# A change to a kernel

A Trainium2 kernel in raw Bass. Each change is traced through the code before it is run; then its result is given, and at the end why.

## The inputs

From the reference program:

~~~python
kernel_name = 'mk_vit_tower_d1_tok_img1024_r4_765c38'
~~~

The reference program's inputs, by name, type and shape:

~~~text
x: float32 [16, 3, 96, 96]
L0_tok_W: float32 [256, 768]
L0_tok_b: float32 [256]
L0_tok_class_token: float32 [1, 1, 256]
L0_tok_pos_embedding: float32 [1, 37, 256]
L0_attn_Wq: float32 [256, 1024]
L0_attn_bq: float32 [1024]
L0_attn_Wk: float32 [256, 1024]
L0_attn_bk: float32 [1024]
L0_attn_Wv: float32 [256, 1024]
L0_attn_bv: float32 [1024]
L0_attn_Wo: float32 [1024, 256]
L0_attn_bo: float32 [256]
L0_ffn_router_w: float32 [256, 8]
L0_ffn_router_b: float32 [8]
L0_ffn_w1: float32 [8, 256, 1024]
L0_ffn_b1: float32 [8, 1024]
L0_ffn_w2: float32 [8, 1024, 256]
L0_ffn_b2: float32 [8, 256]
~~~

## The kernel

This version passes the check below. Parts that the changes do not touch are left out, as marked.

~~~python
from contextlib import ExitStack
import concourse.bass as bass
from concourse import mybir
IMAGES, CHANNELS, SIDE, PATCH = 16, 3, 96, 16
GRID = SIDE // PATCH
SEQ = GRID * GRID + 1
TOKENS = IMAGES * SEQ
D = 256
DC = D // 128
PATCH_IN = CHANNELS * PATCH * PATCH
PC = PATCH_IN // 128
HEADS, HD = 16, 64
PAIRS = HEADS * HD // 128
EXPERTS, HIDDEN = 8, 1024
HC = HIDDEN // 128
CAP = -(-TOKENS * 5 // (EXPERTS * 4))
SLOTS = EXPERTS * CAP
HALF_SLOTS = SLOTS // 2
EMB_ROWS = SEQ + 2
LOW_ROWS = 64
ALL_ROWS = 112
TILES = [(s, min(128, TOKENS - s)) for s in range(0, TOKENS, 128)]
NT = len(TILES)
PER = 3
AT = [(s, min(PER * SEQ, TOKENS - s)) for s in range(0, TOKENS, PER * SEQ)]
W3 = PER * SEQ
HALF = TOKENS // 2
EPS = 1e-5
BIG = 2.0 ** 126
WARM_UP = 10
# ... lines 31 to 41 stand in the diff
    with ctx:
        def sem(name):
            return ctx.enter_context(nc.semaphore(name))
        arena = ctx.enter_context(nc.sbuf_tensor("arena", [128, 212736 // 4], f32))
# ... lines 46 to 52 left out
        def sb(name, shape, dt, offset=None):
            n_bytes = 2 if dt == bf16 else 4
            for n in shape[1:]:
                n_bytes *= n
            return nc.alloc_sbuf_tensor_at(name, shape, dt, offset=region(n_bytes) if offset is None else offset)
# ... lines 58 to 62 left out
        r_qk = region(4 * 2 * PAIRS * TOKENS)
        r_e = region(4 * 4 * 8 * W3)
        r_lnT = region(4 * DC * TOKENS)
        r_ot = region(4 * PAIRS * TOKENS)
        w_raw = sb("w_raw", [128, 3, DC, 1024], f32, r_own[0])
        w_hi = sb("w_hi", [128, 3, DC, 1024], f32r, r_qkvw)
        wqk_lo = [sb(f"wqk_lo{o}", [128, 2, DC, 512], f32r, r_ot + o * 4 * PAIRS // 2 * TOKENS) for o in range(2)]
        wv_lo = sb("wv_lo", [128, DC, 1024], f32r, r_e)
        lnT_hi = sb("lnT_hi", [128, DC, TOKENS], f32r, r_lnT)
        lnT_lo = sb("lnT_lo", [128, DC, TOKENS], f32r, r_own[0] + 2 * EXPERT_BYTES - 4 * DC * TOKENS)
        b2_sb = sb("b2_sb", [CAP, EXPERTS, D], f32, r_qkvw + EXPERT_BYTES)
        patches_sb = sb("patches_sb", [128, NT, PC, 128], f32, r_patch)
        wT_sb = sb("wT_sb", [128, PC, D], f32, r_patch + 4 * NT * PC * 128)
        split_hi = sb("split_hi", [128, NT - SPLIT, PC, 128], f32r, r_qk)
        split_lo = sb("split_lo", [128, NT - SPLIT, PC, 128], f32r, r_qk + 4 * (NT - SPLIT) * PC * 128)
        wT_hi = sb("wT_hi", [128, PC, D], f32r, r_qk + 8 * (NT - SPLIT) * PC * 128)
        wT_lo = sb("wT_lo", [128, PC, D], f32r, r_qk + 8 * (NT - SPLIT) * PC * 128 + 4 * PC * D)
        v_rows = sb("v_rows", [128, NT, 1024], f32, r_patch)
        v_sb = sb("v_sb", [W3, len(AT), 1024], f32, r_v)
# ... lines 82 to 88 stand in the diff
        x_lo = sb("x_lo", [128, NT, D], f32r, r_e + 4 * NT * D)
        oT_hi = sb("oT_hi", [128, PAIRS, TOKENS], f32r, r_ot)
        oT_lo = sb("oT_lo", [128, PAIRS, TOKENS], f32r, r_own[0])
        wo_hi = sb("wo_hi", [128, PAIRS, D], f32r, r_own[0] + 4 * PAIRS * TOKENS)
# ... lines 93 to 100 stand in the diff
        w1_sb = [sb(f"w1_{e}", [128, DC, HIDDEN], f32, slot_at[e]) for e in range(EXPERTS)]
        w2_sb = [sb(f"w2_{e}", [128, HC, D], f32, slot_at[e] + 4 * DC * HIDDEN) for e in range(EXPERTS)]
        w2_lo = [sb(f"w2_lo{e}", [128, HC, D], f32r, slot_at[e] + 4 * DC * HIDDEN) for e in range(EXPERTS)]
        r_wo = region(4 * PAIRS * D)
        wo_sb = sb("wo_sb", [128, PAIRS, D], f32, r_wo)
        wo_lo = sb("wo_lo", [128, PAIRS, D], f32r, r_wo)
        w2_hi = [sb(f"w2_hi{i}", [128, HC, D], f32r, r) for i, r in enumerate((r_wo, r_e))]
# ... lines 108 to 111 left out
        h_sb = sb("h_sb", [128, NT, D], f32)
        ln_sb = sb("ln_sb", [128, 3, D], f32)
        lnT_sb = sb("lnT_sb", [128, DC, TOKENS], f32, r_lnT)
# ... lines 115 to 146 left out
        gate_parts = sb("gate_parts", [128, NT, PARTS], f32r)
# ... lines 148 to 152 left out
        row_at = sb("row_at", [ROWS, EXPERTS], u32, r_lnT + 128)
        warm = sb("warm", [1, 1], f32)
        zeros_bf = sb("zeros_bf", [128, 512], bf16, r_e)
        slot_gate_hi = sb("slot_gate_hi", [CAP, EXPERTS], f32)
        slot_gate = sb("slot_gate", [CAP, EXPERTS], f32)
        bank = [ctx.enter_context(nc.psum_tensor(f"bank{i}", [128, 512], f32)) for i in range(8)]
        ident = const_sb[:, C_ID:C_ID + 128]
        ones = const_sb[:, C_ONE:C_ONE + 128]
        slot_no = const_sb[:, C_SLOT:C_SLOT + CAP]
# ... lines 162 to 165 left out
        def sems(names):
            return [sem(n) for n in names.split()]
        const_in, ident_in, emb_in, bv_in, bqk_in, wo_in, bo_in, router_in, b1_in, b2_in = sems(
            "const_in ident_in emb_in bv_in bqk_in wo_in bo_in router_in b1_in b2_in")
        wT_in = [sem(f"wT_in{i}") for i in range(2)]
        half_in = [[sem(f"half_in{t}_{i}") for i in range(2)] for t in range(SPLIT)]
        emb_hi_ready, emb_ready, sel_ready, sqrt_table, exp_table = sems("emb_hi_ready emb_ready sel_ready sqrt_table exp_table")
# ... lines 173 to 204 stand in the diff
            "zero_ready w_lo_ready hb_ready norm_ready x_hi_ready x_lo_ready upto_ready w2_hi_ready w2_lo0_ready w2_lo1_ready wo_lo_ready")
        V_BANKS, QK_BANKS, LATE_QK_BANK = [0, 1, 2], [3, 4, 7], 7
        EMBED_BANKS = range(NT)
        E_BANKS = [4, 5]
        WO_BANKS = [7, 7, 0, 7, 3]
        LNT2_BANKS = [1, 5, 1, 5, 5]
# ... lines 211 to 218 stand in the diff
        def out_bank(g):
            return bank[7 if g == 6 else 6]
        def score_bank(g, b):
            return bank[2 * (g % 2) + b]
        GROUPS = [(0, len(AT) - 1)] + [(0, a) for a in range(len(AT) - 1)] + [(1, a) for a in range(len(AT))]
        NG = len(GROUPS)
        QK_UNITS = [(pair, which, half) for pair in range(PAIRS // 2) for which in range(2) for half in range(2)]
        QK_UNITS += [(pair, which, half) for half in range(2) for pair in range(PAIRS // 2, PAIRS) for which in range(2)]
# ... lines 227 to 230 left out
        for s, places in enumerate(LATE_PLACES):
# ... lines 232 to 234 left out
        WO_STEP = NG - 2
# ... lines 236 to 240 left out
        for t, (ts, tn) in enumerate(TILES):
            for a, (s, n) in enumerate(AT):
                lo, hi = max(s, ts), min(s + n, ts + tn)
                whole = lo + max(0, hi - lo) // 16 * 16
# ... lines 245 to 251 stand in the diff
            return LATE_AT.get((step, k))
        block = ctx.enter_context(nc.Block())
        @block.sync
        def _(sp):
            for i in range(2):
                cs = slice(i * PC // 2, (i + 1) * PC // 2)
                for t in range(SPLIT):
                    sp.dma_start(patches_sb[:, t, cs, :], patches[:, t, cs, :]).then_inc(half_in[t][i], 16)
            for t in range(SPLIT, NT):
                sp.dma_start(patches_sb[:, t, :, :], patches[:, t, :, :]).then_inc(patches_in[t], 16)
                if t == SPLIT:
                    sp.dma_start(const_sb[:, 0:C_TRI], consts[:, 0:C_TRI]).then_inc(ident_in, 16)
            sp.dma_start(const_sb[:, C_TRI:C_END], consts[:, C_TRI:C_END]).then_inc(const_in, 16)
            for i, w in ((2, wv), (0, wq), (1, wk)):
                sp.dma_start(w_raw[:, i, :, :], w.rearrange("(c p) n -> p c n", p=128)).then_inc(w_in[i], 16)
                if i == 2:
                    sp.dma_start(bv_sb[:, :], bv.unsqueeze(0).to_broadcast([128, 1024])).then_inc(bv_in, 16)
            sp.dma_start(wo_sb[:, :, :], wo.rearrange("(c p) n -> p c n", p=128)).then_inc(wo_in, 16)
            sp.dma_start(bqk_sb[:, :, :], bqk).then_inc(bqk_in, 16)
            sp.dma_start(bo_sb[:, :], bo.unsqueeze(0).to_broadcast([128, D])).then_inc(bo_in, 16)
            sp.dma_start(rw_sb[:, :, :], rw.rearrange("(c p) n -> p c n", p=128)).then_inc(router_in, 16)
            sp.dma_start(rb_sb[:, :], rb.unsqueeze(0).to_broadcast([128, EXPERTS])).then_inc(router_in, 16)
            sp.dma_start(b1_sb[:, :, :], b1).then_inc(b1_in, 16)
            def load_expert(e):
                sp.dma_start(w1_sb[e][:, :, :], w1[e].rearrange("(c p) n -> p c n", p=128)).then_inc(expert_in[e], 16)
                sp.dma_start(w2_sb[e][:, :, :], w2[e].rearrange("(c p) n -> p c n", p=128)).then_inc(expert_in[e], 16)
            for t, a, first_row, end_row in V_MOVES:
                sp.wait_ge(v_ready, V_ORDER.index((t, 1)) + 1)
                sp.dma_start(v_sb[first_row - AT[a][0]:end_row - AT[a][0], a, :],
                             v_rows[first_row - TILES[t][0]:end_row - TILES[t][0], t, :]).then_inc(v_grouped, 16)
            sp.wait_ge(v_grouped, 16 * len(V_MOVES))
            load_expert(0)
            sp.wait_ge(v_mm, 2 * NT)
            sp.wait_ge(qk_mm, len(QK_UNITS))
            load_expert(1)
            sp.dma_start(b2_sb[:, :, :], b2.unsqueeze(0).to_broadcast([CAP, EXPERTS, D])).then_inc(b2_in, 16)
            sp.wait_ge(pv_mm, NG)
            load_expert(2)
# ... lines 290 to 315 stand in the diff
            pool.memset(top8[:, :, :], 0.0).then_inc(zero_ready, 1)
            pool.memset(first[:, :, :], 0.0).then_inc(zero_ready, 1)
            pool.memset(slot[:, :, :], 0.0).then_inc(zero_ready, 1)
            pool.memset(chosen[:, :, :], 0.0).then_inc(zero_ready, 1)
            for t in range(SPLIT + 1, NT):
                pool.wait_ge(split_hi_ready, t - SPLIT + 1)
                pool.tensor_tensor(split_lo[:, t - SPLIT, :, :], patches_sb[:, t, :, :],
                                   split_hi[:, t - SPLIT, :, :].bitcast(f32), ALU.subtract).then_inc(split_lo_ready, 1)
            for k, (i, c, half) in enumerate(W_PIECES):
# ... lines 325 to 329 left out
                pool.tensor_tensor(lo, w_raw[:, i, c, cols], w_hi[:, i, c, cols].bitcast(f32), ALU.subtract)\
                    .then_inc(w_lo_ready, 1)
            for k in range(WO_PIECES):
                cs = slice(k * PAIRS // WO_PIECES, (k + 1) * PAIRS // WO_PIECES)
                pool.wait_ge(wo_hi_ready, k + 1)
                pool.tensor_tensor(wo_lo[:, cs, :], wo_sb[:, cs, :], wo_hi[:, cs, :].bitcast(f32),
                                   ALU.subtract).then_inc(wo_lo_ready, 1)
            pool.wait_ge(bo_in, 16)
            for t, (s, n) in enumerate(TILES):
                pool.wait_ge(h_ready, t + 1)
                pool.tensor_tensor(h_sb[0:n, t, :], h_sb[0:n, t, :], bo_sb[0:n, :], ALU.add).then_inc(hb_ready, 1)
# ... lines 341 to 347 left out
            def low_x(t):
                n = TILES[t][1]
                pool.wait_ge(x_hi_ready, t + 1)
                pool.tensor_tensor(x_lo[0:n, t, :], ln_sb[0:n, (NT + t) % 3, :], x_hi[0:n, t, :].bitcast(f32),
                                   ALU.subtract).then_inc(x_lo_ready, 1)
            def sum_chosen(t):
# ... lines 354 to 357 left out
                else:
                    pool.wait_ge(upto_ready, t)
                    pool.tensor_tensor(chosen_upto[:, t, :], chosen_upto[:, t - 1, :], chosen[:, t, :],
                                       ALU.add).then_inc(upto_ready, 1)
# ... lines 362 to 370 left out
            def low_w2(e):
                cs = slice(HC // 2, HC)
                pool.wait_ge(w2_hi_ready, 2 * e + 2)
                pool.tensor_tensor(w2_lo[e][:, cs, :], w2_sb[e][:, cs, :], w2_hi[e % 2][:, cs, :].bitcast(f32),
                                   ALU.subtract).then_inc(w2_lo1_ready, 1)
            def add_y(e):
# ... lines 377 to 386 stand in the diff
            low_w2(1)
# ... lines 388 to 393 stand in the diff
                cs = slice(i * PC // 2, (i + 1) * PC // 2)
                act.dma_start(wT_sb[:, cs, :], wT[:, cs, :]).then_inc(wT_in[i], 16)
            act.dma_start(emb_sb[:, :], emb).then_inc(emb_in, 16)
            act.wait_ge(zeros_ready, 1)
            act.activation(warm[:, :], zeros_bf[0:1, 0:1], ACT.Sqrt).then_inc(sqrt_table, 1)
            def std_of(i):
                n = TILES[i % NT][1]
                act.wait_ge(mv_ready, i + 1)
                act.activation(std[0:n, i:i + 1], mean_var[0:n, i, 1:2], ACT.Sqrt, bias=eps[0:n, :]).then_inc(std_ready, 1)
            def copy_lnT(i):
                s, n = TILES[i % NT]
                act.wait_ge(ln_T, i + 1)
                src = lnT_bank(i)[:, 0:D].rearrange("p (c n) -> p c n", c=DC)[:, :, 0:n]
                if i < NT:
                    act.activation(lnT_hi[:, :, s:s + n], src, ACT.Copy).then_inc(lnT_hi_ready, 1)
                else:
                    act.activation(lnT_sb[:, :, s:s + n], src, ACT.Copy).then_inc(lnT_ready, 1)
            def weight_high(k):
# ... lines 412 to 414 left out
                act.activation(w_hi[:, i, c, cols], w_raw[:, i, c, cols], ACT.Copy).then_inc(w_hi_ready, 1)
            act.wait_ge(emb_in, 16)
            act.activation(sel_r[:, :].rearrange("p (i s) -> p i s", i=IMAGES),
                           emb_sb[:, D:D + SEQ].unsqueeze(1).to_broadcast([ALL_ROWS, IMAGES, SEQ]), ACT.Copy).then_inc(sel_ready, 1)
            def copy_h(t):
                n = TILES[t][1]
                act.wait_ge(ln_ready, t + 1)
                act.activation(h_sb[0:n, t, :], bank[EMBED_BANKS[t]][0:n, 0:D], ACT.Copy).then_inc(h_ready, 1)
            def high_patches(t):
                act.wait_ge(patches_in[t], 16)
                act.activation(split_hi[:, t - SPLIT, :, :], patches_sb[:, t, :, :], ACT.Copy).then_inc(split_hi_ready, 1)
# ... lines 426 to 451 left out
            act.activation(maskR[:, :, :], const_sb[:, C_MR:C_MR + W3].unsqueeze(1).to_broadcast([128, 4, W3]),
                           ACT.Copy).then_inc(bf_ready, 1)
            act.activation(maskL[:, :], const_sb[:, C_ML:C_ML + W3], ACT.Copy).then_inc(bf_ready, 1)
            act.activation(ones_bf[:, :], ones, ACT.Copy).then_inc(bf_ready, 1)
            act.activation(upto_bf[:, :], const_sb[:, C_TRI:C_TRI + 128], ACT.Copy).then_inc(bf_ready, 1)
            act.activation(gate_parts[:, :, 2 * EXPERTS:PARTS], token_no, ACT.Copy).then_inc(token_no_ready, 1)
# ... lines 458 to 461 left out
            for u in range(EARLY):
                pair, which, half = QK_UNITS[u]
                act.wait_ge(qk_mm, u + 1)
                act.activation((qT_sb, kT_sb)[which][:, pair, half * HALF:(half + 1) * HALF],
                               bank[QK_BANKS[u % 3]][:, 0:HALF], ACT.Identity,
                               bias=bqk_sb[:, which, pair:pair + 1]).then_inc(qk0_ready, 1)
            def exps(g, b):
# ... lines 469 to 472 left out
                for j in range(4):
                    act.activation(e_sb[0:n, g % 2, b, j, 0:n], score_bank(g, b)[0:n, j * W3:j * W3 + n], ACT.Exp,
                                   bias=neg_max[0:n, g % 2, b, j:j + 1],
                                   accum_out=row_sum[0:n, g % 2, b, j:j + 1]).then_inc(exp_ready, 1)
            def copy_oT(g):
# ... lines 478 to 480 left out
                act.activation(oT_hi[:, 4 * o:4 * o + 4, s:s + n],
                               out_bank(g)[:, 0:4 * W3].rearrange("p (j n) -> p j n", j=4)[:, :, 0:n],
                               ACT.Copy).then_inc(oT_ready, 1)
# ... lines 484 to 490 left out
            def high_x(t):
                n = TILES[t][1]
                act.wait_ge(ln_ready, NT + t + 1)
                act.activation(x_hi[0:n, t, :], ln_sb[0:n, (NT + t) % 3, :], ACT.Copy).then_inc(x_hi_ready, 1)
            def copy_logits(t):
                n = TILES[t][1]
                act.wait_ge(top_at_ready, t + 1)
                act.activation(logits[0:n, t, :], bank[ROUTER_BANKS[t]][0:n, LOGIT_COLS], ACT.Copy).then_inc(logits_ready, 1)
# ... lines 499 to 507 left out
            act.wait_ge(e_T, 2 * NG)
# ... lines 509 to 517 left out
            def high_w2(e, halves=(0, 1)):
# ... lines 519 to 522 left out
                    act.wait_ge(dispatch_mm, 2 * NT)
                    act.wait_ge(x_lo_ready, NT)
                else:
                    act.wait_ge(down_mm, e - 1)
# ... lines 527 to 535 stand in the diff
            copy_lnT(NT + 4)
            copy_logits(3)
            act.activation(warm[:, :], eps[0:1, :], ACT.Exp).then_inc(exp_table, 1)
            copy_logits(4)
            act.wait_ge(shifted_ready, 1)
            act.activation(gate_exp[:, :, :], shifted[:, :, :], ACT.Exp).then_inc(gate_exp_ready, 1)
            act.wait_ge(b1_in, 16)
            act.activation(warm[:, :], b1_sb[0:1, 0, 0:1], ACT.Gelu).then_inc(gelu_table, 1)
            for half in range(2):
                act.wait_ge(dispatch_mm, 2 * NT - 1 + half)
                act.activation(xe_sb[:, 0, 4 * half:4 * half + 4, :],
                               bank[XE_BANKS[0][half]][:, 0:HALF_SLOTS].rearrange("p (e c) -> p e c", e=4),
# ... lines 548 to 554 stand in the diff
                    act.wait_ge(slot_gate_ready, 1)
                act.activation(b2_sb[:, e, :], b2_sb[:, e, :], ACT.Copy, scale=slot_gate[:, e:e + 1])\
                   .then_inc(b2_gated, 1)
            for e in range(EXPERTS):
                for q in range(2):
                    act.wait_ge(up_mm, 2 * e + q + 1)
                    if e >= 1:
                        act.wait_ge(hidden_ready, 2 * (e - 1) + q + 1)
                    else:
                        act.wait_ge(xe0_ready, q + 1)
                    for k in range(4):
# ... lines 566 to 583 stand in the diff
                    high_w2(e + 1)
# ... lines 585 to 593 stand in the diff
                t = i % NT
                n = TILES[t][1]
                src = bank[EMBED_BANKS[t]][0:n, 0:D] if i < NT else h_sb[0:n, t, :]
                dve.bn_stats(stats[0:n, i, :], src).then_inc(stats_ready, 1)
                dve.wait_ge(stats_ready, i + 1)
                dve.bn_aggr(mean_var[0:n, i, :], stats[0:n, i, :]).then_inc(mv_ready, 1)
            def normalise(i):
                t = i % NT
                n = TILES[t][1]
                dve.wait_ge(std_ready, i + 1)
# ... lines 604 to 610 left out
                dve.tensor_scalar(ln_sb[0:n, i % 3, :], src, mean_var[0:n, i, 0:1],
                                  rstd[0:n, i:i + 1], ALU.subtract, ALU.mult).then_inc(ln_ready, 1)
            def lnT_low(t):
                s, n = TILES[t]
                dve.wait_ge(lnT_hi_ready, t + 1)
                dve.tensor_tensor(lnT_lo[:, :, s:s + n],
                                  lnT_bank(t)[:, 0:D].rearrange("p (c n) -> p c n", c=DC)[:, :, 0:n],
                                  lnT_hi[:, :, s:s + n].bitcast(f32), ALU.subtract).then_inc(lnT_lo_ready, 1)
# ... lines 619 to 629 left out
            dve.tensor_tensor(emb_parts[LOW_ROWS:ALL_ROWS, :], emb_sb[LOW_ROWS:ALL_ROWS, 0:D],
                              emb_parts[LOW_ROWS:ALL_ROWS, :].bitcast(f32), ALU.subtract).then_inc(emb_ready, 1)
            dve.wait_ge(split_hi_ready, 1)
            dve.tensor_tensor(split_lo[:, 0, :, :], patches_sb[:, SPLIT, :, :], split_hi[:, 0, :, :].bitcast(f32),
                              ALU.subtract).then_inc(split_lo0_ready, 1)
# ... lines 635 to 642 left out
            for u, (t, half) in enumerate(V_ORDER):
                n = TILES[t][1]
                dve.wait_ge(v_mm, u + 1)
                dve.tensor_tensor(v_rows[0:n, t, half * 512:(half + 1) * 512], bank[V_BANKS[u % 3]][0:n, :],
                                  bv_sb[0:n, half * 512:(half + 1) * 512], ALU.add).then_inc(v_ready, 1)
# ... lines 648 to 654 left out
            def row_max(g, b):
                n = AT[GROUPS[g][1]][1]
                dve.wait_ge(scores_mm, 2 * g + b + 1)
                if g >= 2:
                    dve.wait_ge(exp_ready, 8 * (g - 2) + 4 * (b + 1))
# ... lines 660 to 671 left out
            def inverse_sums(g, b):
                n = AT[GROUPS[g][1]][1]
                dve.wait_ge(exp_ready, 8 * g + 4 * (b + 1))
# ... lines 675 to 677 left out
            def low_oT(g):
                o, a = GROUPS[g]
                s, n = AT[a]
                dve.wait_ge(oT_ready, g + 1)
                dve.tensor_tensor(oT_lo[:, 4 * o:4 * o + 4, s:s + n],
                                  out_bank(g)[:, 0:4 * W3].rearrange("p (j n) -> p j n", j=4)[:, :, 0:n],
                                  oT_hi[:, 4 * o:4 * o + 4, s:s + n].bitcast(f32), ALU.subtract).then_inc(oT_lo_ready, 1)
            def late_qk(u):
                if u is not None:
                    pair, which, half = QK_UNITS[u]
                    dve.wait_ge(qk_mm, u + 1)
                    dve.tensor_scalar((qT_sb, kT_sb)[which][:, pair, half * HALF:(half + 1) * HALF],
                                      late_bank(u - EARLY)[:, 0:HALF], bqk_sb[:, which, pair:pair + 1], None,
                                      ALU.add).then_inc(qk1_ready, 1)
            def split_bias():
# ... lines 693 to 696 left out
                dve.tensor_tensor(rb_low[:, 0, :], rb_sb[:, :], rb_high[:, 0, :], ALU.subtract).then_inc(rb_low_ready, 1)
# ... lines 698 to 700 left out
                dve.tensor_tensor(rb_low[:, 1, :], rb_low[:, 0, :], rb_high[:, 1, :], ALU.subtract).then_inc(rb_low_ready, 1)
# ... lines 702 to 773 left out
            def choose(t):
# ... lines 775 to 784 left out
                dve.scalar_tensor_tensor(chosen[0:n, t, :], expert_no[0:n, :], top_at[0:n, t, 1:2],
                                         first[0:n, t, :], ALU.is_equal, ALU.add).then_inc(chosen_ready, 1)
# ... lines 787 to 816 left out
            dve.tensor_tensor(shifted[:, :, :], logits[:, :, :], top8[:, :, 0:1].to_broadcast([128, NT, EXPERTS]),
                              ALU.subtract).then_inc(shifted_ready, 1)
            place(4)
            dve.wait_ge(gate_exp_ready, 1)
            dve.tensor_reduce(gate_sum[:, :], gate_exp[:, :, :], AX.X, ALU.add).then_inc(gate_sum_ready, 1)
# ... lines 822 to 827 left out
            dve.tensor_copy(gate_parts[:, :, 0:EXPERTS], gates[:, :, :]).then_inc(gate_hi_ready, 1)
            dve.wait_ge(gate_hi_ready, 1)
            dve.tensor_tensor(gate_parts[:, :, EXPERTS:2 * EXPERTS], gates[:, :, :],
                              gate_parts[:, :, 0:EXPERTS].bitcast(f32), ALU.subtract).then_inc(gate_lo_ready, 1)
# ... lines 832 to 836 left out
            def slot_gates():
                dve.wait_ge(gate_T, 1)
                picked = bank[GATE_BANKS[0]][0:CAP, 0:EXPERTS * PARTS]
                dve.tensor_copy(slot_gate_hi[:, :], picked[:, 0::PARTS + 1]).then_inc(slot_gate_hi_ready, 1)
                dve.tensor_copy(token_low[:, :], picked[:, 2 * EXPERTS::PARTS]).then_inc(token_low_ready, 1)
# ... lines 842 to 855 left out
                dve.tensor_copy(row_at[0:CAP, :], row_found[:, :]).then_inc(row_at_ready, 1)
            def split_hidden(e):
                for q in range(2):
                    cs = slice(q * HC // 2, (q + 1) * HC // 2)
                    dve.wait_ge(gelu_ready, 8 * e + 4 * (q + 1))
                    if e >= 2:
                        dve.wait_ge(down_mm, e - 1)
# ... lines 863 to 865 left out
                    dve.tensor_tensor(hidden_lo[:, e % 2, cs, :], hidden, hidden_hi[:, e % 2, cs, :].bitcast(f32),
                                      ALU.subtract).then_inc(hidden_ready, 1)
            def low_w2(e):
                cs = slice(0, HC // 2)
                dve.wait_ge(w2_hi_ready, 2 * e + 1)
                dve.tensor_tensor(w2_lo[e][:, cs, :], w2_sb[e][:, cs, :], w2_hi[e % 2][:, cs, :].bitcast(f32),
                                  ALU.subtract).then_inc(w2_lo0_ready, 1)
            dve.memset(y_sb[64:ROWS, :, :], 0.0).then_inc(y_blank, 1)
            low_w2(0)
            split_hidden(0)
            dve.tensor_scalar(row_at[:, :], ones[0:ROWS, 0:EXPERTS], spare[0:ROWS, :], -1.0, ALU.mult, ALU.add)\
               .then_inc(row_blank_ready, 1)
            for e in range(EXPERTS):
# ... lines 879 to 884 left out
                dve.wait_ge(down_mm, e + 1)
                dve.wait_ge(b2_gated, e + 1)
                if e >= 2:
                    dve.wait_ge(y_added, 16 * (e - 1))
                dve.scalar_tensor_tensor(y_sb[0:CAP, e % 2, :], bank[DOWN_BANKS[e % 2]][0:CAP, 0:D], slot_gate[:, e:e + 1],
# ... lines 890 to 908 stand in the diff
            def embed_half(t, half):
                n = TILES[t][1]
                dst = bank[EMBED_BANKS[t]][0:n, 0:D]
                pe.wait_ge(half_in[t][half], 16)
                pe.wait_ge(wT_in[half], 16)
                for c in range(half * PC // 2, (half + 1) * PC // 2):
                    mm(dst, patches_sb[:, t, c, 0:n], wT_sb[:, c, :], start=c == 0, stop=False)
            def embed(t):
                n = TILES[t][1]
# ... lines 918 to 922 left out
                for c in range(PC):
                    mm(dst, hi[:, c, :], wT_hi[:, c, :], start=c == 0, stop=False)
# ... lines 925 to 931 left out
            def add_rows(t):
                s, n = TILES[t]
                dst = bank[EMBED_BANKS[t]][0:n, 0:D]
                mm(dst, sel_r[:, s:s + n], emb_parts[:, :], start=False, stop=True).then_inc(patch_mm, 1)
            def transpose_ln(i):
# ... lines 937 to 941 left out
                if i == NT:
                    pe.wait_ge(exp_ready, 8 * (NG - 1))
                elif i == NT + 1:
                    pe.wait_ge(eT_ready, 2 * NG)
                elif i > NT + 1:
                    pe.wait_ge(lnT_ready, i - NT - 1 if i < 2 * NT - 1 else i - NT)
                for c in range(DC):
                    last = pe.transpose(lnT_bank(i)[:, c * 128:c * 128 + n], ln_sb[0:n, i % 3, c * 128:(c + 1) * 128],
                                        ident[0:n, 0:n])
                last.then_inc(ln_T, 1)
            def project_v(u):
# ... lines 953 to 960 left out
                for c in range(DC):
                    parts = ((lnT_hi, w_hi[:, 2, c, cols]), (lnT_hi, wv_lo[:, c, cols]), (lnT_lo, w_hi[:, 2, c, cols]))
                    for k, (x, w) in enumerate(parts):
                        last = mm(bank[V_BANKS[u % 3]][0:n, :], x[:, c, s:s + n], w,
                                  start=c == 0 and k == 0, stop=c == DC - 1 and k == 2)
                last.then_inc(v_mm, 1)
            def project_qk(u):
# ... lines 968 to 970 left out
                if u < EARLY:
                    dst = bank[QK_BANKS[u % 3]][:, 0:HALF]
                    if u >= 3:
                        pe.wait_ge(qk0_ready, u - 2)
                else:
# ... lines 976 to 979 left out
                    elif u == EARLY:
                        pe.wait_ge(qk0_ready, EARLY - 1)
# ... lines 982 to 985 left out
                for c in range(DC):
                    hi, lo = w_hi[:, which, c, rows], wqk_lo[pair // 4][:, which, c, lo_rows]
                    for k, (w, x) in enumerate(((hi, lnT_hi), (hi, lnT_lo), (lo, lnT_hi))):
                        last = mm(dst, w, x[:, c, tokens], start=c == 0 and k == 0, stop=c == DC - 1 and k == 2)
                last.then_inc(qk_mm, 1)
            pe.wait_ge(zeros_ready, 1)
            for _ in range(WARM_UP):
                last = mm(bank[7][:, :], zeros_bf[:, 0:128], zeros_bf[:, :], start=True, stop=True)
            last.then_inc(warm_mm, 1)
# ... lines 995 to 1006 left out
            pe.wait_ge(h_ready, len(V_BANKS))
# ... lines 1008 to 1014 left out
            pe.wait_ge(h_ready, NT)
# ... lines 1016 to 1020 left out
            def scores(g):
# ... lines 1022 to 1025 left out
                for b, rows in enumerate(both):
                    if g >= 2:
                        pe.wait_ge(exp_ready, 8 * (g - 2) + 4 * (b + 1))
# ... lines 1029 to 1031 left out
                for j in range(4):
                    for b, rows in enumerate(both):
                        last = mm(score_bank(g, b)[0:n, j * W3:j * W3 + n], qT_sb[rows, 4 * o + j, s:s + n],
                                  kT_sb[rows, 4 * o + j, s:s + n], start=not masked, stop=j == 3 or not masked)
                        if j == 3:
                            last.then_inc(scores_mm, 1)
            def transpose_e(g, halves=(0, 1)):
                n = AT[GROUPS[g][1]][1]
                for b in halves:
# ... lines 1041 to 1043 left out
                    for j in range(4):
                        last = pe.transpose(bank[E_BANKS[b]][0:n, j * W3:j * W3 + n], e_sb[0:n, g % 2, b, j, 0:n],
                                            ident[0:n, 0:n])
                    last.then_inc(e_T, 1)
            def weigh_v(g):
# ... lines 1049 to 1055 left out
                if before:
                    pe.wait_ge(oT_lo_ready, before[-1] + 1)
                for j in range(4):
                    for b in range(2):
                        head = 2 * (4 * o + j) + b
                        last = mm(out_bank(g)[64 * b:64 * b + 64, j * W3:j * W3 + n],
                                  v_sb[0:n, a, head * HD:(head + 1) * HD], eT_sb[0:n, g % 2, b, j, 0:n],
                                  start=True, stop=True)
                last.then_inc(pv_mm, 1)
            def project_out(t, part):
                s, n = TILES[t]
                if part == 0:
                    pe.wait_ge(oT_lo_ready, len(AT) + (s + n - 1) // W3 + 1)
# ... lines 1069 to 1073 left out
                    else:
                        pe.wait_ge(exp_ready, 8 * (NG - 1) if WO_BANKS[t] < 2 else 8 * NG)
                for c in range(part * PAIRS // 2, (part + 1) * PAIRS // 2):
                    hi, lo = oT_hi[:, c, s:s + n], oT_lo[:, c, s:s + n]
                    for k, (x, w) in enumerate(((hi, wo_hi), (hi, wo_lo), (lo, wo_hi))):
                        last = mm(bank[WO_BANKS[t]][0:n, 0:D], x, w[:, c, :],
                                  start=c == 0 and k == 0, stop=c == PAIRS - 1 and k == 2)
                if part == 1:
                    last.then_inc(wo_mm, 1)
            def route(t):
                s, n = TILES[t]
                pe.wait_ge(lnT_ready, t + 1)
                if ROUTER_BANKS[t] == 2:
                    pe.wait_ge(exp_ready, 8 * NG)
                elif ROUTER_BANKS[t] == 3:
                    pe.wait_ge(h2_ready, 5)
                elif t == 0:
                    pe.wait_ge(eT_ready, 2 * NG)
# ... lines 1092 to 1096 left out
                mm(dst, ones_bf[0:RB_ROWS, 0:n], rb_parts[:, :], start=False, stop=True).then_inc(router_mm, 1)
            def count(t):
                n = TILES[t][1]
# ... lines 1100 to 1102 left out
                if t:
                    pe.wait_ge(upto_ready, t)
                    mm(dst, ones_bf[:, 0:n], chosen_upto[:, t - 1, :], start=True, stop=False)
                mm(dst, upto_bf[0:n, 0:n], chosen[0:n, t, :], start=t == 0, stop=True).then_inc(count_mm, 1)
            def dispatch(t, halves=(0, 1)):
                n = TILES[t][1]
                pe.wait_ge(x_lo_ready, t + 1)
                for half in halves:
                    pe.wait_ge(p_ready, t + 1 if t < NT - 1 else t + 1 + half)
                    for c in range(DC):
                        for part in (x_hi, x_lo):
                            last = mm(bank[XE_BANKS[c][half]][:, 0:HALF_SLOTS], part[0:n, t, c * 128:(c + 1) * 128],
# ... lines 1115 to 1141 stand in the diff
                last.then_inc(gate_T, 1)
            for step in range(NG):
                if step == 0:
                    project_qk(late_unit(0, 0))
                    pe.wait_ge(bf_ready, 4)
                    pe.wait_ge(v_ready, 2 * NT)
                    pe.wait_ge(qk0_ready, len(QK_UNITS) // 2)
                    pe.wait_ge(lnT_lo_ready, NT)
                    pe.wait_ge(wo_lo_ready, WO_PIECES)
                if step == 1:
                    pe.wait_ge(qk0_ready, EARLY)
# ... lines 1153 to 1203 left out
            pe.wait_ge(lnT_ready, 3)
# ... lines 1205 to 1210 left out
            count(3)
            dispatch(2)
            dispatch(3, (0,))
# ... lines 1214 to 1221 stand in the diff
                    pe.wait_ge(xe0_ready, e // 4 + 1)
                    pe.wait_ge(xe1_ready, e // 4 + 1)
                for q in range(2):
# ... lines 1225 to 1230 left out
                    for k in range(4):
                        hc = 4 * q + k
                        for c in range(DC):
                            last = mm(bank[UP_BANKS[q]][:, k * CAP:(k + 1) * CAP], w1_sb[e][:, c, hc * 128:(hc + 1) * 128],
                                      xe_sb[:, c, e, :], start=c == 0, stop=c == DC - 1)
# ... lines 1236 to 1242 stand in the diff
                    if c % (HC // 2) == 0:
                        k = c // (HC // 2)
                        pe.wait_ge(hidden_ready, 2 * e + k + 1)
                        pe.wait_ge((w2_lo0_ready, w2_lo1_ready)[k], e + 1)
                    hi, lo = hidden_hi[:, e % 2, c, :], hidden_lo[:, e % 2, c, :]
                    for k, (x, w) in enumerate(((hi, w2_hi[e % 2]), (hi, w2_lo[e]), (lo, w2_hi[e % 2]))):
# ... lines 1249 to 1275 stand in the diff
            slot_gate_cols()
            for e in range(1, EXPERTS):
# ... lines 1278 to 1285 stand in the diff
    c[:, C_ID:C_ID + 128] = np.eye(128)
    c[:, C_TRI:C_TRI + 128] = np.triu(np.ones((128, 128)))
    c[:, C_ONE:C_ONE + 128] = 1.0
    c[:, C_SLOT:C_SLOT + CAP] = np.arange(1, CAP + 1)
# ... lines 1290 to 1294 left out
    c[:, C_SPARE] = TOKENS + 1 + np.arange(128)
    for i in range(PER):
        mine = slice(i * SEQ, (i + 1) * SEQ)
# ... lines 1298 to 1306 left out
def kernel(x, L0_tok_W, L0_tok_b, L0_tok_class_token, L0_tok_pos_embedding, L0_attn_Wq, L0_attn_bq, L0_attn_Wk,
# ... lines 1308 to 1317 left out
    consts, sel = constants()
    emb = np.zeros((ALL_ROWS, D + SEQ), np.float32)
    for first_row in (0, LOW_ROWS):
        emb[first_row:first_row + SEQ, 0:D] = np.asarray(L0_tok_pos_embedding)[0]
        emb[first_row + SEQ, 0:D] = np.asarray(L0_tok_b)
        emb[first_row + SEQ + 1, 0:D] = np.asarray(L0_tok_class_token)[0, 0]
        emb[first_row:first_row + EMB_ROWS, D:] = sel
    arrays = {
        "patches": padded.reshape(PC, 128, NT, 128).transpose(1, 2, 0, 3),
        "wT": np.asarray(L0_tok_W).T.reshape(PC, 128, D).transpose(1, 0, 2),
        "emb": emb, "consts": consts,
        "wq": L0_attn_Wq, "wk": L0_attn_Wk, "wv": L0_attn_Wv,
        "bqk": np.stack([np.asarray(L0_attn_bq), np.asarray(L0_attn_bk)]).reshape(2, PAIRS, 128).transpose(2, 0, 1),
        "bv": L0_attn_bv, "wo": L0_attn_Wo, "bo": L0_attn_bo, "rw": L0_ffn_router_w, "rb": L0_ffn_router_b,
        "w1": L0_ffn_w1, "b1": np.asarray(L0_ffn_b1).reshape(EXPERTS, HC, 128).transpose(2, 0, 1),
        "w2": L0_ffn_w2, "b2": L0_ffn_b2,
    }
# ... lines 1335 to 1342 stand in the diff
~~~

## The check

Each version is built for the chip and then run in the instruction-level simulator with its race detector on. The run must end, and the outputs must be finite and agree with the reference within bounds. A version can fail by a data race, a semaphore race, a deadlock, NaN or inf, wrong values, a read of memory that it has not written, or a refusal by the build. The simulator fills memory that was never written with NaN and refuses most reads of bytes that still belong to an earlier tile.

## Change 1, to the kernel above

~~~diff
--- before.py
+++ after.py
@@ -31,11 +31,9 @@
 SPLIT = 2
 RB_ROWS = 65
 C_ID, C_EPS, C_TRI, C_ONE, C_SLOT, C_EXP, C_ML, C_MR, C_TOK, C_SPARE, C_END = 0, 128, 136, 264, 392, 488, 496, 608, 720, 730, 736
-NEAR = 2
-FAR = EXPERTS - NEAR
 ROWS = 96
 PARTS = 2 * EXPERTS + 2
-def build(nc, patches, wT, emb, consts, wq, wk, wv, bqk, bv, wo, bo, rw, rb, w1, b1, w2, b2, sums, out):
+def build(nc, patches, wT, emb, consts, wq, wk, wv, bqk, bv, wo, bo, rw, rb, w1, b1, w2, b2, out):
     f32, f32r, bf16, u32 = mybir.dt.float32, mybir.dt.float32r, mybir.dt.bfloat16, mybir.dt.uint32
     ALU, ACT, AX = mybir.AluOpType, mybir.ActivationFunctionType, mybir.AxisListType
     ctx = ExitStack()
@@ -82,7 +80,6 @@
         qT_sb = sb("qT_sb", [128, PAIRS, TOKENS], f32, r_qk)
         kT_sb = sb("kT_sb", [128, PAIRS, TOKENS], f32, r_qk + 4 * PAIRS * TOKENS)
         p_sb = sb("p_sb", [128, NT, EXPERTS, CAP], f32r, r_qk)
-        pT_sb = sb("pT_sb", [CAP, NEAR, TOKENS], f32r, r_qk + 4 * PAIRS * TOKENS)
         e_sb = sb("e_sb", [W3, 2, 2, 4, W3], f32, r_e)
         eT_sb = sb("eT_sb", [W3, 2, 2, 4, W3], f32, r_e + 4 * 16 * W3)
         x_hi = sb("x_hi", [128, NT, D], f32r, r_e)
@@ -93,8 +90,6 @@
         xe_sb = sb("xe_sb", [128, DC, EXPERTS, CAP], f32, r_ot)
         y_at = r_ot + 4 * DC * SLOTS
         y_sb = sb("y_sb", [ROWS, 2, D], f32, y_at)
-        y_hi = sb("y_hi", [CAP, NEAR, D], f32r, y_at + 4 * 2 * D)
-        y_lo = sb("y_lo", [CAP, NEAR, D], f32r, y_at + 4 * (2 + NEAR) * D)
         hidden_hi = sb("hidden_hi", [128, 2, HC, CAP], f32r, y_at + 4 * 6 * D)
         hidden_lo = sb("hidden_lo", [128, 2, HC, CAP], f32r, r_v + EXPERT_BYTES)
         slot_at = [r_patch, r_qkvw, r_v, r_own[0], r_own[1], r_patch, r_qkvw, r_v]
@@ -173,32 +168,30 @@
         patches_in = [None] + [sem(f"patches_in{t}") for t in range(1, NT)]
         w_in = [sem(f"w_in{i}") for i in range(3)]
         expert_in = [sem(f"expert_in{e}") for e in range(EXPERTS)]
-        out_sent = sem("out_sent")
-        sums_set, y_added = sems("sums_set y_added")
-        sums_in = [sem(f"sums_in{i}") for i in range(3)]
+        out_set, y_added = sems("out_set y_added")
         v_grouped, wT_hi_ready, wT_lo_ready, split_hi_ready, split_lo0_ready, split_lo_ready = sems(
             "v_grouped wT_hi_ready wT_lo_ready split_hi_ready split_lo0_ready split_lo_ready")
         V_ORDER = [(0, 0), (1, 0), (0, 1), (1, 1)] + [(t, half) for t in range(2, NT) for half in range(2)]
         (patch_mm, ln_T, v_mm, qk_mm, scores_mm, e_T, pv_mm, wo_mm, router_mm, count_mm, dispatch_mm, gate_mm,
-         gate_T, p_T, up_mm, down_mm, y_final) = sems(
+         gate_T, up_mm, down_mm) = sems(
             "patch_mm ln_T v_mm qk_mm scores_mm e_T pv_mm wo_mm router_mm count_mm dispatch_mm gate_mm "
-            "gate_T p_T up_mm down_mm y_final")
+            "gate_T up_mm down_mm")
         warm_mm = sem("warm_mm")
         rb_zero, rb_high_ready, rb_low_ready, rb_ready = sems("rb_zero rb_high_ready rb_low_ready rb_ready")
-        (h_ready, std_ready, lnT_hi_ready, lnT_ready, qk0_ready, exp_ready, oT_ready, pT_ready, gate_exp_ready,
+        (h_ready, std_ready, lnT_hi_ready, lnT_ready, qk0_ready, exp_ready, oT_ready, gate_exp_ready,
          xe0_ready, gate_rows_ready, gelu_table, gelu_ready) = sems(
-            "h_ready std_ready lnT_hi_ready lnT_ready qk0_ready exp_ready oT_ready pT_ready gate_exp_ready "
+            "h_ready std_ready lnT_hi_ready lnT_ready qk0_ready exp_ready oT_ready gate_exp_ready "
             "xe0_ready gate_rows_ready gelu_table gelu_ready")
         (zeros_ready, wo_hi_ready, oT_lo_ready, bf_ready, stats_ready, mv_ready, rstd_ready, ln_ready, lnT_lo_ready, w_hi_ready, v_ready, qk1_ready,
          max_ready, inv_ready, eT_ready, h2_ready, top_ready, top_at_ready, first_ready, chosen_ready, logits_ready,
          slot_ready, p_ready, shifted_ready, gate_sum_ready, gate_inv_ready, gates_ready, gate_hi_ready,
          gate_lo_ready, xe1_ready, slot_gate_hi_ready, slot_gate_ready, hidden_hi_ready, hidden_ready,
-         y_hi_ready, y_ready, out_ready) = sems(
+         ) = sems(
             "zeros_ready wo_hi_ready oT_lo_ready bf_ready stats_ready mv_ready rstd_ready ln_ready lnT_lo_ready w_hi_ready v_ready qk1_ready "
             "max_ready inv_ready eT_ready h2_ready top_ready top_at_ready first_ready chosen_ready logits_ready "
             "slot_ready p_ready shifted_ready gate_sum_ready gate_inv_ready gates_ready gate_hi_ready "
             "gate_lo_ready xe1_ready slot_gate_hi_ready slot_gate_ready hidden_hi_ready hidden_ready "
-            "y_hi_ready y_ready out_ready")
+            "")
         (token_no_ready, token_low_ready, token_ready, spare_ready, row_found_ready, row_at_ready, y_gated, y_blank, row_blank_ready, b2_gated) = sems(
             "token_no_ready token_low_ready token_ready spare_ready row_found_ready row_at_ready y_gated y_blank row_blank_ready b2_gated")
         zero_ready, w_lo_ready, hb_ready, norm_ready, x_hi_ready, x_lo_ready, upto_ready, w2_hi_ready, w2_lo0_ready, w2_lo1_ready, wo_lo_ready = sems(
@@ -211,8 +204,7 @@
         ROUTER_BANKS = [4, 2, 4, 3, 4]
         LOGIT_COLS, COUNT_COLS = slice(0, EXPERTS), slice(EXPERTS, 2 * EXPERTS)
         XE_BANKS = [[0, 1], [2, 7]]
-        P_BANK, GATE_BANKS = 6, [3, 2]
-        TAIL_AT = HALF_SLOTS
+        GATE_BANKS = [3, 2]
         UP_BANKS, HIDDEN_BANKS, DOWN_BANKS = [4, 7], [0, 1], [5, 6]
         def lnT_bank(i):
             return bank[5 + i % 2 if i < NT else LNT2_BANKS[i - NT]]
@@ -245,7 +237,6 @@
                 V_MOVES += [(t, a, x, y) for x, y in ((lo, whole), (whole, hi)) if x < y]
         V_PIECES = 4
         WO_PIECES = 4
-        OUT_PARTS = [(0, 2, 0, 128), (2, 2, 256, 128), (4, 1, TILES[4][0], TILES[4][1])]
         def late_bank(k):
             return bank[6 if k in (1, 3) else LATE_QK_BANK]
         def late_unit(step, k):
@@ -290,26 +281,17 @@
             sp.wait_ge(wo_mm, NT)
             load_expert(3)
             load_expert(4)
-            def set_sums(t):
+            def set_out(t):
                 s, n = TILES[t]
                 sp.wait_ge(h2_ready, t + 1)
-                sp.dma_start(sums[s:s + n, :], h_sb[0:n, t, :]).then_inc(sums_set, 16)
+                sp.dma_start(out[s:s + n, :], h_sb[0:n, t, :]).then_inc(out_set, 16)
             for t in range(NT):
-                set_sums(t)
+                set_out(t)
             for e, used in ((5, 0), (6, 1), (7, 2)):
                 sp.wait_ge(down_mm, used + 1)
                 load_expert(e)
-            sp.wait_ge(y_added, 16 * FAR)
-            for i, (t, m, s, n) in enumerate(OUT_PARTS):
-                sp.dma_start(h_sb[0:n, t:t + m, :], sums[s:s + m * n, :].rearrange("(m p) n -> p m n", p=n))\
-                  .then_inc(sums_in[i], 16)
-            for i, (t, m, s, n) in enumerate(OUT_PARTS):
-                if i == 1:
-                    continue
-                sp.wait_ge(out_ready, i + 1)
-                sp.dma_start(out[s:s + m * n, :].rearrange("(m p) n -> p m n", p=n), h_sb[0:n, t:t + m, :])\
-                  .then_inc(out_sent, 16)
-            sp.wait_ge(out_sent, 16 * len(OUT_PARTS))
+            sp.wait_ge(out_set, 16 * NT)
+            sp.wait_ge(y_added, 16 * EXPERTS)
         @block.gpsimd
         def _(pool):
             pool.memset(logits[:, :, :], 0.0).then_inc(zero_ready, 1)
@@ -377,10 +359,10 @@
                 pool.wait_ge(y_gated, e + 1)
                 if e == 0:
                     pool.wait_ge(row_at_ready, 1)
-                    pool.wait_ge(sums_set, 16 * NT)
+                    pool.wait_ge(out_set, 16 * NT)
                 else:
                     pool.wait_ge(y_added, 16 * e)
-                pool.indirect_dma_start(sums[:, :], bass.IndirectOffsetOnAxis(ap=row_at[:, e:e + 1], axis=0),
+                pool.indirect_dma_start(out[:, :], bass.IndirectOffsetOnAxis(ap=row_at[:, e:e + 1], axis=0),
                                         y_sb[:, e % 2, :], None, compute_op=ALU.add).then_inc(y_added, 16)
             pool.wait_ge(gate_lo_ready, 1)
             low_w2(0)
@@ -388,6 +370,8 @@
             for e in range(2, EXPERTS):
                 add_y(e - 2)
                 low_w2(e)
+            add_y(EXPERTS - 2)
+            add_y(EXPERTS - 1)
         @block.scalar
         def _(act):
             for i in range(2):
@@ -527,9 +511,6 @@
                 for k in halves:
                     cs = slice(k * HC // 2, (k + 1) * HC // 2)
                     act.activation(w2_hi[e % 2][:, cs, :], w2_sb[e][:, cs, :], ACT.Copy).then_inc(w2_hi_ready, 1)
-            def copy_pT(i):
-                act.wait_ge(p_T, i + 1)
-                act.activation(pT_sb[:, i, 0:512], bank[P_BANK][0:CAP, :], ACT.Copy).then_inc(pT_ready, 1)
             std_of(NT + 4)
             high_w2(0, (0,))
             high_x(4)
@@ -548,7 +529,6 @@
                                ACT.Copy).then_inc(xe0_ready, 1)
                 if half == 0:
                     high_w2(0, (1,))
-            copy_pT(0)
             def gate_b2(e):
                 if e == 0:
                     act.wait_ge(b2_in, 16)
@@ -566,18 +546,12 @@
                         c = 4 * q + k
                         act.activation(bank[HIDDEN_BANKS[q]][:, k * CAP:(k + 1) * CAP],
                                        bank[UP_BANKS[q]][:, k * CAP:(k + 1) * CAP], ACT.Gelu, bias=b1_sb[:, e, c:c + 1]).then_inc(gelu_ready, 1)
-                if e == 0:
-                    copy_pT(1)
                 if e == 1:
                     for half in range(2):
                         act.wait_ge(gate_mm, half + 1)
                         act.activation(gate_rows[:, 4 * half:4 * half + 4, :],
                                        bank[GATE_BANKS[half]][0:PARTS, 0:HALF_SLOTS].rearrange("p (e c) -> p e c", e=4),
                                        ACT.Copy).then_inc(gate_rows_ready, 1)
-                    for half in range(2):
-                        act.activation(pT_sb[:, half, 512:TOKENS],
-                                       bank[GATE_BANKS[half]][0:CAP, TAIL_AT:TAIL_AT + TOKENS - 512],
-                                       ACT.Copy).then_inc(pT_ready, 1)
                 if e >= 2:
                     gate_b2(e - 1)
                 if e + 1 < EXPERTS:
@@ -585,9 +559,6 @@
                 if e == 1:
                     gate_b2(0)
             gate_b2(EXPERTS - 1)
-            t, m, s, n = OUT_PARTS[1]
-            act.wait_ge(out_ready, 2)
-            act.dma_start(out[s:s + m * n, :].rearrange("(m p) n -> p m n", p=n), h_sb[0:n, t:t + m, :])               .then_inc(out_sent, 16)
         @block.vector
         def _(dve):
             def moments(i):
@@ -890,19 +861,6 @@
                                          b2_sb[:, e, :], ALU.mult, ALU.add).then_inc(y_gated, 1)
                 if e + 2 < EXPERTS:
                     low_w2(e + 2)
-                if e >= FAR:
-                    i = e - FAR
-                    dve.wait_ge(y_gated, e + 1)
-                    dve.tensor_copy(y_hi[:, i, :], y_sb[0:CAP, e % 2, :]).then_inc(y_hi_ready, 1)
-                    dve.wait_ge(y_hi_ready, i + 1)
-                    dve.tensor_tensor(y_lo[:, i, :], y_sb[0:CAP, e % 2, :], y_hi[:, i, :].bitcast(f32), ALU.subtract)\
-                       .then_inc(y_ready, 1)
-            for i, (t, m, s, n) in enumerate(OUT_PARTS):
-                dve.wait_ge(sums_in[i], 16)
-                dve.wait_ge(y_final, i + 1)
-                dve.tensor_tensor(h_sb[0:n, t:t + m, :], h_sb[0:n, t:t + m, :],
-                                  bank[i][0:n, 0:m * D].rearrange("p (m n) -> p m n", m=m), ALU.add)\
-                   .then_inc(out_ready, 1)
         @block.tensor
         def _(pe):
             mm = pe.matmul
@@ -1115,27 +1073,18 @@
                                       p_sb[0:n, t, 4 * half:4 * half + 4, :].rearrange("p e c -> p (e c)"),
                                       start=t == 0 and part is x_hi, stop=t == NT - 1 and part is x_lo)
                     last.then_inc(dispatch_mm, 1)
-            def transpose_p(i):
-                if i:
-                    pe.wait_ge(pT_ready, i)
-                for t in range(NT - 1):
-                    last = pe.transpose(bank[P_BANK][0:CAP, t * 128:(t + 1) * 128], p_sb[:, t, FAR + i, :].bitcast(f32),
-                                        ident[:, :])
-                last.then_inc(p_T, 1)
             def slot_gate_rows():
                 pe.wait_ge(slot_ready, NT)
                 pe.wait_ge(gate_lo_ready, 1)
                 pe.wait_ge(token_no_ready, 1)
                 for half in range(2):
                     for t, (s, n) in enumerate(TILES):
-                        mm(bank[GATE_BANKS[half]][0:PARTS, 0:HALF_SLOTS], gate_parts[0:n, t, :],
-                           p_sb[0:n, t, 4 * half:4 * half + 4, :].rearrange("p e c -> p (e c)"),
-                           start=t == 0, stop=t == NT - 1)
-                    pe.transpose(bank[GATE_BANKS[half]][0:CAP, TAIL_AT:TAIL_AT + n],
-                                 p_sb[0:n, NT - 1, FAR + half, :].bitcast(f32), ident[0:n, 0:n]).then_inc(gate_mm, 1)
+                        last = mm(bank[GATE_BANKS[half]][0:PARTS, 0:HALF_SLOTS], gate_parts[0:n, t, :],
+                                  p_sb[0:n, t, 4 * half:4 * half + 4, :].rearrange("p e c -> p (e c)"),
+                                  start=t == 0, stop=t == NT - 1)
+                    last.then_inc(gate_mm, 1)
             def slot_gate_cols():
                 pe.wait_ge(gate_rows_ready, 2)
-                pe.wait_ge(pT_ready, NEAR + 1)
                 for e in range(EXPERTS):
                     last = pe.transpose(bank[GATE_BANKS[0]][0:CAP, e * PARTS:(e + 1) * PARTS], gate_rows[:, e, :],
                                         ident[0:PARTS, 0:PARTS])
@@ -1214,8 +1163,6 @@
             count(4)
             dispatch(3, (1,))
             dispatch(4)
-            pe.wait_ge(oT_lo_ready, NG)
-            transpose_p(0)
             def up(e):
                 pe.wait_ge(expert_in[e], 32)
                 if e % 4 == 0:
@@ -1236,7 +1183,7 @@
                     last.then_inc(up_mm, 1)
             def down(e):
                 if e == 1:
-                    pe.wait_ge(pT_ready, NEAR)
+                    pe.wait_ge(oT_lo_ready, NG)
                 if e >= 2:
                     pe.wait_ge(y_gated, e - 1)
                 for c in range(HC):
@@ -1249,27 +1196,7 @@
                         last = mm(bank[DOWN_BANKS[e % 2]][0:CAP, 0:D], x, w[:, c, :],
                                   start=c == 0 and k == 0, stop=c == HC - 1 and k == 2)
                 last.then_inc(down_mm, 1)
-            def combine(e):
-                i = e - FAR
-                if i == 0:
-                    pe.wait_ge(hidden_ready, 2 * EXPERTS)
-                    pe.wait_ge(pT_ready, 2 * NEAR)
-                def product(part, t):
-                    s, n = TILES[t]
-                    return mm(bank[t // 2][0:n, (t % 2) * D:(t % 2 + 1) * D], pT_sb[:, i, s:s + n], part[:, i, :],
-                              start=i == 0 and part is y_hi and t % 2 == 0,
-                              stop=i == NEAR - 1 and part is y_lo and (t % 2 == 1 or t == NT - 1), skip_group_check=True)
-                pe.wait_ge(y_hi_ready, i + 1)
-                for tiles in ((0, 1), (2, 3), (4,)):
-                    for t in tiles:
-                        product(y_hi, t)
-                    pe.wait_ge(y_ready, i + 1)
-                    for t in tiles:
-                        last = product(y_lo, t)
-                    if i == NEAR - 1:
-                        last.then_inc(y_final, 1)
             up(0)
-            transpose_p(1)
             up(1)
             slot_gate_rows()
             down(0)
@@ -1278,8 +1205,6 @@
                 if e + 1 < EXPERTS:
                     up(e + 1)
                 down(e)
-            for e in range(FAR, EXPERTS):
-                combine(e)
 def constants():
     import numpy as np
     c = np.zeros((128, C_END), np.float32)
@@ -1335,8 +1260,7 @@
     arrays = {k: np.ascontiguousarray(v) for k, v in arrays.items()}
     nc = bacc.Bacc("TRN2", target_bir_lowering=False, num_devices=1)
     args = [nc.dram_tensor(k, a.shape, mybir.dt.from_np(a.dtype), kind="ExternalInput").ap() for k, a in arrays.items()]
-    out = nc.dram_tensor("out", (TOKENS, D), mybir.dt.float32, kind="ExternalOutput").ap()
-    sums = nc.dram_tensor("sums", (TOKENS + ROWS, D), mybir.dt.float32, kind="Internal").ap()
-    build(nc, *args, sums, out)
+    out = nc.dram_tensor("out", (TOKENS + ROWS, D), mybir.dt.float32, kind="ExternalOutput").ap()
+    build(nc, *args, out)
     r = run_bass_kernel_spmd(nc, [arrays], core_ids=[0])
-    return r.results[0]["out"].reshape(IMAGES, SEQ, D)
+    return r.results[0]["out"][0:TOKENS].reshape(IMAGES, SEQ, D)
~~~

### Trace

**Step 1. The hunks in order.**
- Constants: NEAR and FAR go; `build` loses `sums`.
- Buffers: `pT_sb`, `y_hi`, `y_lo` go; `hidden_hi` keeps `y_at + 4 * 6 * D`.
- Semaphores: `out_sent`, `sums_set`, `sums_in`, `p_T`, `y_final`, `pT_ready`, `y_hi_ready`, `y_ready`, `out_ready` go; `out_set` comes.
- Banks: P_BANK (6) and TAIL_AT go; GATE_BANKS stays [3, 2]. OUT_PARTS goes.
- SP: `set_out` stores h_sb straight to `out`; the read-back and final stores go; two final waits come.
- Pool: scatter-add targets `out`; `add_y(6)` and `add_y(7)` are added.
- ACT: `copy_pT`, the tail copies and the output DMA go.
- DVE: the near split and final adds go.
- PE: `transpose_p`, tail transposes, `combine` and three pT_ready waits go; `oT_lo_ready` moves into `down(1)`.
- Host: `out` has TOKENS + ROWS rows and is sliced.

**Step 2. Sizes.** TOKENS = 16·37 = 592, giving tiles of 128 four times and 80, so NT = 5. CAP = ceil(2960/32) = 93, HALF_SLOTS = 372, ROWS = 96. `out` has 688 rows. AT has 6 groups of at most 111 tokens, so NG = 12.

**Step 3. Name lists.** Do tuples and strings agree? The PE tuple ends `gate_T, up_mm, down_mm`, as does its string. The ACT tuple drops pT_ready on both sides. The long tuple ends `hidden_hi_ready, hidden_ready,` and its string ends `hidden_hi_ready hidden_ready ` followed by `""`; split gives the same count. `out_set, y_added` match. Every printed use of a removed name is removed too; elided lines cannot be checked.

**Step 4. Is the sum complete?** `set_out` waits `h2_ready, t + 1` and stores h_sb, the residual that was formerly reloaded and completed by the final add. Experts 0..5 were already scattered; 6 and 7 came through `combine`. Both now come from `y_sb[:, e % 2, :]`, which DVE writes as bank × slot_gate + gated b2 for every e. The row indices exist for columns 6 and 7: `row_at[:, :]` is blanked over all EXPERTS columns and `row_at[0:CAP, :]` takes the whole of `row_found`. `token_low` picks `2 * EXPERTS::PARTS`, eight columns. Each contribution is therefore added exactly once.

**Step 5. Index range and duplicates.** The blank is spare − 1 = 592 + p, so p = 95 gives row 687, the last of 688. The spare rows differ by partition. A token takes at most one slot of an expert, since its two choices differ, so no index repeats within one DMA, which the Trainium skill demands of accumulating scatters on its DMA page. The row_found arithmetic is in elided lines, unchanged.

**Step 6. Order of the adds in DRAM.** Can an accumulate overlap another access of the same bytes? add_y(0) waits `out_set, 16 * NT` = 80, the total of five 16-increments, so every residual row has landed. add_y(e) waits `y_added, 16 * e`: 16 for e = 1, 64 for e = 4, 112 for e = 7. Only one accumulate is in flight at a time. SP ends on `out_set` 80 and `y_added` 128, both full totals, so no partial count is trusted. That ordering is complete.

**Step 7. y_sb reuse.** DVE for e ≥ 2 waits `y_added, 16 * (e - 1)`: e = 2 needs 16, so add 0 is done; e = 7 needs 96, so add 5 is done, freeing slot 1. add_y(6) reads slot 0 and nothing writes it after e = 6. The y_gated wait of e + 1 precedes each read.

**Step 8. Do the new Pool instructions make a cycle?** Pool order runs add_y(4), low_w2(6), add_y(5), low_w2(7), add_y(6), add_y(7). low_w2(7) waits w2_hi_ready 16, from ACT `high_w2(7)`, which waits down_mm 6. down(5) needs none of adds 6 and 7. down(7) needs low_w2(7), which stands behind add_y(5) needing y_gated 6; that comes from e = 5 and y_added 64. DVE e = 7 needs only adds 0..5. The chain moves forward at every link, and nobody but SP's end waits on adds 6 and 7.

**Step 9. Removed waits on bank 6.** down(1) writes DOWN_BANKS[1] = 6. Earlier users are `out_bank(g)` for g other than 6, read by ACT and then by DVE in low_oT. The moved `pe.wait_ge(oT_lo_ready, NG)` stands before the write under `if e == 1`. Moreover project_out(4) already waited 6 + 591//111 + 1 = 12. With the P_BANK transposes gone, nothing else fills bank 6 in between. Later odd experts wait `y_gated, e - 1`, after DVE's read.

**Step 10. Bank 5 and down(0).** Last earlier user is the transpose for i = NT + 4, drained by `copy_lnT(NT + 4)`. ACT's gelus come after it on a strict FIFO, and `hidden_ready` follows `gelu_ready`; also route(4) waits lnT_ready 5. down(0) waits hidden_ready, so it comes after.

**Step 11. What did transpose_p(1) order besides itself?** Its wait of pT_ready 1 placed up(1) after both ACT xe0 copies. up(1) writes banks 4 and 7, whereas those copies read banks 0 and 1, which ACT itself rewrites as HIDDEN_BANKS under `xe0_ready`. Bank 7 as XE_BANKS[1][1] is read by DVE, which pT_ready never covered. The waits inside `up` at 1225-1230 are elided but unchanged. Nothing printed depended on the lost wait.

**Step 12. Gate banks.** slot_gate_rows now increments gate_mm on the matmul with t = 4, a completion increment on the last one of each group. Bank 2 held XE half 0, read before xe1_ready 1, which up(0) waits for. slot_gate_cols writes bank 3 columns 0..143. The removed wait of pT_ready 3 protected the tail read; the remaining reader of bank 3 is the gate_rows copy, covered by `gate_rows_ready, 2`. PE and ACT do not meet there.

**Step 13. Unwritten spare rows.** Rows 592..687 of `out` are never stored before an accumulate reads them. Could that count as NaN or a refused read? The old `sums` had the same 688 rows, `set_sums` also wrote only 592, and partitions 93..95 always hit rows 685..687; that rests on a run that passed, with an Internal tensor. Here the tensor is an output, but the values never reach a token row, because each index addresses its own row, and the host returns `[0:TOKENS]`. Whether a checker examines the full tensor is not shown. This remains the one open point.

**Step 14. Other engines.** The scalar DMA at the end goes with its out_ready wait; DVE's removed tail had its sums_in and y_final waits removed too. No surviving wait lacks its increment.

**Step 15. Weighing.** No race, cycle or value loss was found. The riskiest new access is add_y(6) and add_y(7) into `out`, closed by `pool.wait_ge(y_added, 16 * e)` and SP's `y_added, 16 * EXPERTS`. The residual risk is NaN in spare output rows. The forecast is a pass.

Verdict before the run: it passes the check (chance of passing: 88 in 100).

### Result

The version passed the check.

## Why change 1 passed

A near version deadlocked:

~~~text
DeadlockException: Deadlock detected!
simulate(): machine quiescent with 5 timeline(s) still parked — deadlock:
  Core 0: SP is stuck at I-3044 (UnconditionalBranch, just after kernel.py:268): y_added (Sem137) is 96 and must be >= 128. Everything found on this core that adds to it has run; PL I-425 (DMACopy, kernel.py:365) is the last in program order.
  Core 0: ACT is stuck at I-3050 (EventSemaphore, just after kernel.py:534): barrier_Pool_Activation_PE_DVE_SP_release (Sem97) is 0 and must be >= 1. PL I-3059 (EventSemaphore) would add 4, but comes 1 instruction after I-3058, where PL is stuck.
[cut]
~~~

From that version to this one:

~~~diff
--- before.py
+++ after.py
@@ -371,4 +371,6 @@
                 add_y(e - 2)
                 low_w2(e)
+            add_y(EXPERTS - 2)
+            add_y(EXPERTS - 1)
         @block.scalar
         def _(act):
~~~

The easiest place to break was the move of experts 6 and 7 from the removed `combine` to the scatter. The Pool loop `for e in range(2, EXPERTS)` issues `add_y(e - 2)`, so it covers only experts 0 to 5. SP now ends on `sp.wait_ge(y_added, 16 * EXPERTS)`, which is 128, and each add gives 16. The two lines `add_y(EXPERTS - 2)` and `add_y(EXPERTS - 1)` supply the last 32.

The near version lacks just those lines. Its run stopped with SP where `y_added (Sem137) is 96 and must be >= 128`: six adds of 16, with Pool's DMACopy I-425 the last in program order that adds to it. The message also shows ACT held at a barrier whose release Pool would add later.

The rule comes from the code and the message: a wait must not exceed the sum of all increments.

The added calls close no cycle. `add_y(6)` needs `y_gated` 7 and `y_added` 96. `add_y(7)` needs `y_gated` 8 and `y_added` 112. DVE's last wait on the adds is `16 * (e - 1)` = 96 at e = 7. Those waits also keep one accumulate in flight, as the Trainium skill's DMA page requires for the same bytes.

On a chip. No chip run of this version is shown, and a pass in the simulator leaves that open.

The trace in hindsight. The forecast was right. Steps 6 and 8 decided it: the totals 80 and 128 are reached, and the two new calls close no cycle.

Step 1 is false at "three pT_ready waits go": four go, in `transpose_p`, `slot_gate_cols`, `down` and `combine`. Step 8 is false at "nobody but SP's end waits on adds 6 and 7": `add_y(7)` waits `y_added` 112, which needs add 6; step 6 gives that number, and no cycle follows. Step 9's list of earlier users of bank 6 leaves out `late_bank` and `lnT_bank`.

The result settles step 13's doubt for this check: accumulating into the unstored rows 592 to 687 of `out` does not fail it. Steps 3, 5 and 11 rest partly on left-out lines.

To carry over. When a loop's tail moves from one path to another and a final wait is raised to the full count, multiply the calls actually issued, trailing ones after a lagged loop included, by the increment, and compare with that wait.
